# A change to a kernel

A Trainium2 kernel in raw Bass. Each change is traced through the code before it is run; then its result is given, and at the end why.

## The inputs

From the reference program:

~~~python
kernel_name = 'mk_cond_seq_d2_seqx_r4_11c476'
~~~

The reference program's inputs, by name, type and shape:

~~~text
x: float32 [64, 64, 256]
cond_1024: float32 [64, 256]
mask_BxSxSx11_ik0: int32 [64, 64, 64, 11]
L0_cond_W_self: float32 [256, 512]
L0_cond_b_self: float32 [256]
L0_cond_w_bias: float32 [11]
L0_cond_b_bias: float32 []
L0_cond_Wq: float32 [2, 256, 256]
L0_cond_bq: float32 [2, 256]
L0_cond_Wk: float32 [2, 256, 256]
L0_cond_bk: float32 [2, 256]
L0_cond_Wout: float32 [2, 16, 16, 256]
L0_cond_bout: float32 [2, 256]
L1_cond_Wqkv: float32 [256, 768]
L1_cond_bqkv: float32 [768]
L1_cond_Wproj: float32 [256, 256]
L1_cond_bproj: float32 [256]
L1_cond_W1: float32 [256, 1024]
L1_cond_b1: float32 [1024]
L1_cond_W2: float32 [1024, 256]
L1_cond_b2: float32 [256]
L1_cond_Wt: float32 [256, 1536]
L1_cond_bt: float32 [1536]
L1_cond_g1: float32 [256]
L1_cond_be1: float32 [256]
L1_cond_g2: float32 [256]
L1_cond_be2: float32 [256]
~~~

## The kernel

This version passes the check below. Parts that the changes do not touch are left out, as marked.

~~~python
from contextlib import ExitStack
import numpy as np
import concourse.bass as bass
import concourse.mybir as mybir
F32 = mybir.dt.float32
F32R = mybir.dt.float32r
I32 = mybir.dt.int32
ALU = mybir.AluOpType
ACT = mybir.ActivationFunctionType
AX = mybir.AxisListType
NB = 64
N = 64
T = NB * N
M = 20
L = 11
GB = 4
GT = GB * N
NG = NB // GB
NT = 2 * NG
NEG = -9000000000000000.0
EPS = 1e-05
VEC = {}
_at = 0
for _name, _w in (("bself", 2), ("bq0", 2), ("bq1", 2), ("bk0", 2), ("bk1", 2), ("bo0", 2), ("bo1", 2),
                  ("bqkv", 6), ("bproj", 2), ("b1", 8), ("b2", 2), ("bt", 12),
                  ("g1", 2), ("be1", 2), ("g2", 2), ("be2", 2), ("wb", 11), ("bb", 1)):
    VEC[_name] = (_at, _at + _w)
    _at += _w
NV = _at
BLK = (0, 120, 200)
HEADS = ((0, 6), (6, 12), (12, 16))
ROW0 = (0, 0, 40)
MP = 24
WIN = 96
TERMS = ((0, 0), (0, 1), (1, 0))
def build(nc, xT, adj, condT, wS, wL0, wT, wA, wM1, wM2, vecs, ident_in, own_in, outT):
    scratch = nc.dram_tensor("vw_scratch", [NG, MP, 2 * GB * 256], F32)
    scratch = scratch.ap() if hasattr(scratch, "ap") else scratch
    ctx = ExitStack()
    with ctx:
        def sem(name):
            return ctx.enter_context(nc.semaphore(name))
        def sems(name, n):
            return [sem(f"{name}{i}") for i in range(n)]
        PS = ctx.enter_context(nc.psum_tensor("PS", [128, 8, 512], F32))
        def sb(name, shape, dt=F32, on=ctx):
            return on.enter_context(nc.sbuf_tensor(name, shape, dt))
        vec = sb("vec", [128, NV])
        ident = sb("ident", [128, 128])
        ones = sb("ones", [128, 128])
        own = sb("own", [128, 256])
        half = sb("half", [128, 1])
        cT = sb("cT", [128, 2, 64])
        cE = sb("cE", [128, 2, 64])
        TP = sb("TP", [128, 12, 64])
        mA1, mB1, mA2, mB2 = (sb(n, [128, 2, 64]) for n in ("mA1", "mB1", "mA2", "mB2"))
        qb = sb("qb", [128, 2, 64])
        bqs = sb("bqs", [128, 6])
        bo = sb("bo", [128, 2])
        X = sb("X", [128, 2, T])
        wQ = sb("wQ", [128, 2, 1024])
        mx = [sb(f"mx{i}", [128, 2, 16]) for i in range(2)]
        rec = [sb(f"rec{i}", [128, 2, 16]) for i in range(2)]
        st = [sb(f"st{i}", [128, 6]) for i in range(2)]
        mv = [sb(f"mv{i}", [128, 2]) for i in range(2)]
        rs = [sb(f"rs{i}", [128, 1]) for i in range(2)]
        vb = [sb(f"vb{i}", [128, 40]) for i in range(2)]
        cd = [sb(f"cd{i}", [128, 40]) for i in range(2)]
        bias = [[sb(f"bias{g}{i}", [128, 40]) for i in range(2)] for g in range(3)]
        with ExitStack() as on:
# ... lines 71 to 74 left out
            tmp = sb("tmp", [128, 40, L], on=on)
            Vw = sb("Vw", [120, GB, 2, 256], on=on)
            Vr = [sb(f"Vr{i}", [96, 512], on=on) for i in range(2)]
            nzq = [sb(f"nzq{i}", [128, 2, GT], on=on) for i in range(2)]
            Kr = [sb(f"Kr{i}", [128, 4, 80], on=on) for i in range(3)]
            kv = [sb(f"kv{i}", [128, 2, GB, MP], on=on) for i in range(3)]
            sf = [sb(f"sf{i}", [128, 2, GT], on=on) for i in range(3)]
            Q0 = [sb(f"Q0{i}", [128, 2, 2, GT], on=on) for i in range(3)]
            Kd0 = [sb(f"Kd0{i}", [128, 4, GB, 160], on=on) for i in range(3)]
            Vd0 = [sb(f"Vd0{i}", [128, 2, GB, 272], on=on) for i in range(3)]
            t0 = [sb(f"t0{i}", [128, 2, 328], on=on) for i in range(2)]
            PT0 = [sb(f"PT0{i}", [128, 2, 384], on=on) for i in range(2)]
            o0 = [sb(f"o0{i}", [128, 2, 256], on=on) for i in range(2)]
            u0 = [sb(f"u0{i}", [128, 2, 128], on=on) for i in range(2)]
        wt_sb = X[:, :, :].rearrange("p c t -> p (c t)")[:, 5120:8192].rearrange("p (j n) -> p j n", j=2)
        with ExitStack() as on:
            wAr = sb("wAr", [128, 2, 2, 1024], F32R, on=on)
            h1 = [sb(f"h1{i}", [128, 2, 2, GT], F32R, on=on) for i in range(2)]
            xn = [sb(f"xn{i}", [128, 256], on=on) for i in range(2)]
            md = [sb(f"md{i}", [128, 2, 128], on=on) for i in range(2)]
            k1 = [sb(f"k1{i}", [128, 2, GT], on=on) for i in range(2)]
            q1 = [sb(f"q1{i}", [128, 2, GT], on=on) for i in range(3)]
            Kd1 = [sb(f"Kd1{i}", [128, 2, GB, 512], on=on) for i in range(3)]
            Vd1w = [sb(f"Vd1{i}", [128, GB * 272 + 64], on=on) for i in range(3)]
            Vd1 = [x[:, 0:GB * 272].rearrange("p (b k e) -> p b k e", b=GB, e=34) for x in Vd1w]
            y1 = sb("y1", [128, 2, GT], on=on)
            oT = [sb(f"oT{i}", [128, 2, 2, GT], F32R, on=on) for i in range(2)]
            E1 = [sb(f"E1{i}", [128, 2, 512], on=on) for i in range(2)]
            PT1 = [sb(f"PT1{i}", [128, 8, 128], on=on) for i in range(2)]
            o1 = [sb(f"o1{i}", [128, 256], on=on) for i in range(2)]
            oTf = [sb(f"oTf{i}", [128, 2, 128], on=on) for i in range(2)]
        with ExitStack() as on:
# ... lines 107 to 110 left out
            md2 = [sb(f"md2{i}", [128, 2, 128], on=on) for i in range(2)]
            g2 = [sb(f"g2{i}", [128, 2, 8, GT], F32R, on=on) for i in range(2)]
            g32 = [sb(f"g32{i}", [128, 2, GT], on=on) for i in range(2)]
            y2 = sb("y2", [128, 2, GT], on=on)
        wm1, wm2 = wQ, wQ[:, :, :].rearrange("p a (b n) -> p (a b) n", n=256)
        d_c, d_s0, d_s1, d_vec, d_gk, d_gv, d_gq, d_own, d_id, d_t, d_q, d_m1, d_m2, d_out = (
            sem(n) for n in ("d_c", "d_s0", "d_s1", "d_vec", "d_gk", "d_gv", "d_gq", "d_own", "d_id", "d_t", "d_q",
                             "d_m1", "d_m2", "d_out"))
        d_x, d_ad, d_kd0, d_kd1 = sems("d_x", 4), sems("d_ad", 2), sems("d_kd0", 3), sems("d_kd1", 3)
# ... lines 120 to 122 left out
        s_la, s_lb, s_K1, s_Q1, s_V1, s_S1, s_T1, s_O1, s_R1, s_pj = (
            sem(n) for n in ("s_la", "s_lb", "s_K1", "s_Q1", "s_V1", "s_S1", "s_T1", "s_O1", "s_R1", "s_pj"))
# ... lines 125 to 130 left out
        s_wal, s_bs, s_ba, s_be, s_xn, s_md, s_k1, s_m1x, s_d1, s_rc1, s_o1, s_ot, s_y = (
            sem(n) for n in ("s_wal", "s_bs", "s_ba", "s_be", "s_xn", "s_md", "s_k1", "s_m1x", "s_d1", "s_rc1",
                             "s_o1", "s_ot", "s_y"))
        s_w1l, s_w2l, s_bs2, s_ba2, s_be2, s_xn2, s_md2, s_gh, s_gl, s_y2, s_vo = (
            sem(n) for n in ("s_w1l", "s_w2l", "s_bs2", "s_ba2", "s_be2", "s_xn2", "s_md2", "s_gh", "s_gl", "s_y2",
                             "s_vo"))
        s_ce, s_vr, s_q0, s_p, s_pt, s_relu = (sem(n) for n in ("s_ce", "s_vr", "s_q0", "s_p", "s_pt", "s_relu"))
        s_wah, s_zd1, s_hh, s_q1, s_v1, s_e1, s_pt1, s_oh = (
            sem(n) for n in ("s_wah", "s_zd1", "s_hh", "s_q1", "s_v1", "s_e1", "s_pt1", "s_oh"))
# ... lines 140 to 144 left out
        def v(name, c=0, w=1):
            a = VEC[name][0] + c
            return vec[:, a:a + w]
        def spread(ap, n):
            return ap.unsqueeze(len(ap.shape)).to_broadcast([*ap.shape, n])
        def split2(ap, c=2):
            return ap.rearrange("p (c t) -> p c t", c=c)
# ... lines 152 to 155 left out
        def _(e):
# ... lines 157 to 172 left out
            for g in range(NG):
# ... lines 174 to 179 left out
                e.wait_ge(s_vr, g + 1)
                e.dma_start(scratch[g].rearrange("m (b e) -> b m e", b=GB), Vr[g % 2][:, :]).then_inc(d_vr, 16)
                e.wait_ge(d_vr, 16 * (g + 1))
                if g:
                    e.wait_ge(s_vd0, g)
                    e.wait_ge(s_vd1, g)
                e.dma_start(Vw[:, :, :, :].rearrange("r b d e -> r (b d e)"),
                            scratch[g, 0:M, :].unsqueeze(0).to_broadcast([6, M, 2 * GB * 256])).then_inc(d_vw, 16)
                if g + 2 < NG:
                    e.wait_ge(s_bias, 2 * (g + 1))
                    e.dma_start(ad[g % 2][:, :, :], adjv[:, 2 * g + 4:2 * g + 6, :]).then_inc(d_ad[g % 2], 16)
                if 2 <= g < NG - 2:
                    e.wait_ge(s_x1, 2 * (g - 1))
                    e.dma_start(xs[(g + 2) % 4][:, :, :], xTv[:, :, (g + 2) * GT:(g + 3) * GT]
                                ).then_inc(d_x[(g + 2) % 4], 16)
                if g == 1:
                    e.dma_start(wQ[:, :, :], wA).then_inc(d_q, 16)
            e.wait_ge(s_wal, 2)
            e.dma_start(wm1[:, :, :], wM1).then_inc(d_m1, 16)
            for g in range(NG):
                e.wait_ge(s_k1, g + 1)
                e.wait_ge(s_zk1, min(g, 2) + 1)
                e.wait_ge(s_zd1, min(g, 2) + 1)
                for h in range(8):
                    e.dma_start(
                        Kd1[g % 3][16 * h:16 * h + 16, :, :, 64 * h:64 * h + 64].rearrange("p c b k -> p (c b) k"),
                        k1[g % 2][16 * h:16 * h + 16, :, :].rearrange("p c (b k) -> p (c b) k", k=N)
                    ).then_inc(d_kd1[g % 3], 16)
            e.wait_ge(s_w1l, 2)
            e.dma_start(wm2, wM2).then_inc(d_m2, 16)
            for g in range(NG):
                e.wait_ge(s_x3, g + 1)
                tok = slice(g * GT, (g + 1) * GT)
                e.dma_start(outT.rearrange("(c p) t -> p c t", p=128)[:, :, tok], X[:, :, tok]).then_inc(d_out, 16)
            e.wait_ge(d_out, 16 * NG)
        @block.tensor
        def _(e):
            def dense(k, weights, acts, n=GT):
                for c in range(2):
                    for j in range(2):
                        last = e.matmul(PS[:, k, c * n:(c + 1) * n], weights(j, c), acts(j), start=j == 0, stop=j == 1)
                return last
            def product(out, weights, acts, n):
                for j in range(n):
                    for p, q in TERMS:
                        last = e.matmul(out, weights(p, j), acts(q, j), start=j == 0 and p + q == 0,
                                        stop=j == n - 1 and p == 1)
                return last
            def turn(out, x):
                return e.transpose(out, x, ident[:, :])
            e.wait_ge(d_c, 16)
            e.wait_ge(d_s0, 16)
            dense(0, lambda j, c: wSx[:, 2 + j, c * 128:(c + 1) * 128], lambda j: cT[:, j, :], 64).then_inc(s_qbm, 1)
            for g in range(NG + 2):
                if g < NG:
# ... lines 235 to 241 left out
                    e.matmul(PS[:, 0, 0:GT], ones[:, :], x[:, 0, :], start=True, stop=False)
                    e.matmul(PS[:, 0, 0:GT], ones[:, :], x[:, 1, :], start=False, stop=True).then_inc(s_ones, 1)
                    if g:
                        e.wait_ge(s_q0, 2 * g)
                    else:
                        e.wait_ge(d_s1, 16)
                    dense(1, lambda j, c: wSx[:, j, c * 128:(c + 1) * 128], lambda j: x[:, j, :]).then_inc(s_self, 1)
                if g >= 2:
                    for i in range(2):
# ... lines 251 to 319 left out
                def queries(d):
                    if g == 0 and d == 0:
                        e.wait_ge(d_gq, 16)
                    e.wait_ge((s_kr, s_vr)[d], g + 1)
                    dense(d, lambda j, c: wG[:, j, d * 256 + c * 128:d * 256 + (c + 1) * 128],
                          lambda j: sf[g % 3][:, j, :]).then_inc(s_Q, 1)
                if 1 <= g <= NG:
                    weights_turned(0)
# ... lines 328 to 347 left out
            for g in range(NG + 3):
# ... lines 349 to 364 left out
                        a.then_inc(s_la, 1)
                if 1 <= g <= NG:
                    if g == 1:
                        e.wait_ge(s_wal, 2)
                    e.wait_ge(s_hl, 2 * g)
                    if g >= 2:
                        e.wait_ge(s_v1, 2 * (g - 1) - 1)
                    for c in range(2):
                        a = product(PS[:, 2, c * GT:(c + 1) * GT],
                                    lambda p, j: wAr[:, p, j, 256 + c * 128:256 + (c + 1) * 128],
                                    lambda p, j: h1[(g - 1) % 2][:, p, j, :], 2)
                    a.then_inc(s_K1, 1)
                def scores(i):
                    t, s = 2 * (g - 2) + i, (g - 2) % 3
                    for c in range(2):
                        if i == 0 and c == 0:
                            e.wait_ge(s_q1, 2 * (g - 1))
                            e.wait_ge(d_kd1[s], 128 * ((g - 2) // 3 + 1))
                        if i:
                            e.wait_ge(s_d1, 2 * (t - 1) + c + 1)
                        elif t:
                            e.wait_ge(s_ot, t - 1 + c)
                        for b in range(2):
                            a = e.matmul(PS[64 * b:64 * b + 64, 4 + c, :],
                                         q1[s][:, c, (2 * i + b) * N:(2 * i + b + 1) * N], Kd1[s][:, c, 2 * i + b, :],
                                         start=True, stop=True)
                        a.then_inc(s_S1, 1)
                def turned(i):
                    t = 2 * (g - 2) + i
                    for c in range(2):
                        e.wait_ge(s_e1, 2 * t + c + 1)
                        if i:
                            e.wait_ge(s_pt1, 2 * (t - 1) + c + 1)
                        elif g >= 3:
                            e.wait_ge(s_y, 2 * (g - 2))
                        for p in range(4):
                            a = turn(PS[:, 6 + c, p * 128:(p + 1) * 128], E1[i][:, c, p * 128:(p + 1) * 128])
                        a.then_inc(s_T1, 1)
                def values(i):
                    if i == 0:
                        e.wait_ge(s_k1, g)
                    else:
                        e.wait_ge(s_q1, 2 * g)
                    product(PS[:, 2 + i, 0:256], lambda p, j: h1[(g - 1) % 2][:, p, j, i * 128:(i + 1) * 128],
                            lambda p, j: wAr[:, p, j, 512:768], 2).then_inc(s_V1, 1)
                if 2 <= g <= NG + 1:
                    scores(0)
                if 1 <= g <= NG:
                    if g >= 2:
                        e.wait_ge(s_v1, 2 * (g - 1))
                    for c in range(2):
                        a = product(PS[:, 3, c * GT:(c + 1) * GT],
                                    lambda p, j: wAr[:, p, j, c * 128:(c + 1) * 128],
                                    lambda p, j: h1[(g - 1) % 2][:, p, j, :], 2)
                    a.then_inc(s_Q1, 1)
                if g < NG:
# ... lines 421 to 424 left out
                            a = turn(PS[:, i, c * 128:(c + 1) * 128], xn[i][:, c * 128:(c + 1) * 128])
                        a.then_inc(s_lb, 1)
                if 2 <= g <= NG + 1:
                    turned(0)
                    scores(1)
                if 1 <= g <= NG:
                    values(0)
                    values(1)
                if 2 <= g <= NG + 1:
                    s = (g - 2) % 3
                    turned(1)
                    for i in range(2):
                        t = 2 * (g - 2) + i
                        e.wait_ge(s_pt1, 2 * t + 2)
                        e.wait_ge(s_v1, 2 * (g - 2) + i + 1)
                        e.wait_ge(s_d1, 4 * (g - 1))
                        for p in range(8):
                            for b in range(2):
                                lo = 272 * (2 * i + b) + 34 * p
                                a = e.matmul(PS[64 * b:64 * b + 64, 4 + i, 34 * p:34 * p + WIN],
                                             PT1[i][:, p, 64 * b:64 * b + 64], Vd1w[s][:, lo:lo + WIN],
                                             start=True, stop=True)
                        a.then_inc(s_O1, 1)
                    for i in range(2):
                        t = 2 * (g - 2) + i
                        e.wait_ge(s_o1, t + 1)
                        for c in range(2):
# ... lines 452 to 463 left out
                def hidden(m):
                    if m == 0:
                        e.wait_ge(s_hl2, 2 * g)
                        if g == 1:
                            e.wait_ge(s_w1l, 2)
                    if g >= 2:
                        e.wait_ge(s_g, 8 * (g - 2) + m + 2)
                    for c in range(2):
                        a = product(PS[:, 2 + m // 2, c * GT:(c + 1) * GT],
                                    lambda p, j: w1r[:, p, j, (m + c) * 128:(m + c + 1) * 128],
                                    lambda p, j: h2[(g - 1) % 2][:, p, j, :], 2)
                    a.then_inc(s_m1, 1)
                def turn_norm(i):
                    t = 2 * g + i
                    e.wait_ge(s_xn2, t + 1)
                    for c in range(2):
                        a = turn(PS[:, i, c * 128:(c + 1) * 128], xn2[i][:, c * 128:(c + 1) * 128])
                    a.then_inc(s_lb2, 1)
# ... lines 482 to 505 left out
        def _(e):
# ... lines 507 to 527 left out
            e.tensor_scalar(bqs[:, 0:4], v("bq0", 0, 4), 0.25, None, ALU.mult).then_inc(s_setup, 1)
            e.tensor_scalar(bqs[:, 4:6], v("bqkv", 0, 2), 0.25, None, ALU.mult).then_inc(s_setup, 1)
            e.tensor_tensor(bo[:, :], v("bo0", 0, 2), v("bo1", 0, 2), ALU.add).then_inc(s_setup, 1)
            e.wait_ge(s_qbm, 1)
# ... lines 532 to 539 left out
            for s in range(3):
                e.wait_ge(s_zv, s + 1)
                e.tensor_copy(Vd0[s][:, :, :, :].rearrange("p d b (h e) -> p (d b) h e", e=17)[:, :, :, 16],
                              own[:, ::16].unsqueeze(1).to_broadcast([128, 2 * GB, 16])).then_inc(s_tm, 1)
            labels(0)
            for g in range(NG + 2):
# ... lines 546 to 567 left out
                def soften(i):
                    t = 2 * (g - 1) + i
                    t3 = [t0[i][:, d, 0:320].rearrange("p (h m) -> p h m", m=M) for d in range(2)]
                    for d in range(2):
                        e.wait_ge(s_S, 2 * t + d + 1)
                        if d == 0:
                            e.wait_ge(s_bias, t + 1)
                        e.tensor_tensor(t3[d], PS[:, 2 + d, 0:320].rearrange("p (h m) -> p h m", m=M),
                                        bias[(g - 1) % 3][i][:, d * M:(d + 1) * M].unsqueeze(1).to_broadcast([128, 16, M]),
                                        ALU.add).then_inc(s_sb, 1)
                        e.wait_ge(s_sb, 2 * t + d + 1)
                        e.tensor_reduce(mx[i][:, d, :], t3[d], AX.X, ALU.max).then_inc(s_mx, 1)
                def weigh(i):
                    t = 2 * (g - 1) + i
                    for d in range(2):
                        acc = PS[:, 6 + d, 0:272].rearrange("p (h e) -> p h e", e=17)
                        e.wait_ge(s_O, 2 * t + d + 1)
                        e.reciprocal(rec[i][:, d, :], acc[:, :, 16]).then_inc(s_rec, 1)
                        e.wait_ge(s_rec, 2 * t + d + 1)
                        e.tensor_tensor(o0[i][:, d, :].rearrange("p (h e) -> p h e", e=16), acc[:, :, 0:16],
                                        spread(rec[i][:, d, :], 16), ALU.mult).then_inc(s_o, 1)
# ... lines 589 to 591 left out
                if g < NG:
                    e.wait_ge(s_K, g + 1)
                    e.tensor_tensor(Kr[s][:, :, :].rearrange("p c (b m) -> p c b m", m=M),
                                    PS[:, 0, 0:384].rearrange("p (c b m) -> p c b m", c=4, m=MP)[:, :, :, 0:M],
                                    spread(spread(v("bk0", 0, 4), GB), M), ALU.add).then_inc(s_kr, 1)
                if g + 1 < NG:
                    labels(g + 1)
# ... lines 599 to 601 left out
                if g < NG:
# ... lines 603 to 605 left out
                    e.tensor_tensor(Vd0[s][0:120, 1, :, :].rearrange("p b (h e) -> p b h e", e=17)[:, :, :, 0:16],
                                    Vw[:, :, 1, :].rearrange("p b (h e) -> p b h e", e=16),
                                    own[0:120, :].rearrange("p (h e) -> p h e", e=16).unsqueeze(1).to_broadcast(
                                        [120, GB, 16, 16]), ALU.mult).then_inc(s_vd1, 1)
                if g == 1:
                    for h in range(2):
                        e.wait_ge(s_mod, h + 1)
                        e.tensor_tensor(TP[:, 6 * h:6 * h + 6, :], PS[:, 6 + h, 0:384].rearrange("p (c b) -> p c b", c=6),
                                        spread(v("bt", 6 * h, 6), 64), ALU.add).then_inc(s_tp, 1)
                    e.wait_ge(s_tp, 2)
                    for n, (A, B, gn, be, sh) in enumerate(((mA1, mB1, "g1", "be1", 0), (mA2, mB2, "g2", "be2", 6))):
# ... lines 617 to 626 left out
            for j in range(2):
                e.wait_ge(s_wah, j + 1)
                e.tensor_tensor(wAr[:, 1, j, :], wQ[:, j, :], wAr[:, 0, j, :], ALU.subtract).then_inc(s_wal, 1)
            for s in range(3):
                e.wait_ge(s_zd1, s + 1)
                e.memset(Vd1[s][0:64, :, :, 16:17], 1.0).then_inc(s_vo, 1)
                e.memset(Vd1[s][64:128, :, :, 33:34], 1.0).then_inc(s_vo, 1)
            for g in range(NG + 3):
                if g >= 3:
# ... lines 636 to 651 left out
                if 1 <= g <= NG:
                    e.wait_ge(s_K1, g)
                    e.tensor_tensor(k1[(g - 1) % 2][:, :, :], split2(PS[:, 2, :]), spread(v("bqkv", 2, 2), GT),
                                    ALU.add).then_inc(s_k1, 1)
                def soften1(i):
                    t = 2 * (g - 2) + i
                    for c in range(2):
                        S = PS[:, 4 + c, :].rearrange("p (h k) -> p h k", k=N)
                        m = mx[i][:, 0, 8 * c:8 * c + 8]
                        e.wait_ge(s_S1, 2 * t + c + 1)
                        e.tensor_reduce(m, S, AX.X, ALU.max).then_inc(s_m1x, 1)
                        e.wait_ge(s_m1x, 2 * t + c + 1)
                        e.tensor_tensor(E1[i][:, c, :].rearrange("p (h k) -> p h k", k=N), S, spread(m, N),
                                        ALU.subtract).then_inc(s_d1, 1)
                if 2 <= g <= NG + 1:
                    soften1(0)
                if g < NG:
                    for i in range(2):
                        t = 2 * g + i
                        e.wait_ge(s_pw, t + 1)
                        e.tensor_scalar(xn[i][:, :], PS[:, i, 0:256], mv[i][:, 0:1], rs[i][:, 0:1], ALU.subtract,
                                        ALU.mult).then_inc(s_xn, 1)
                    for i in range(2):
                        t, b0 = 2 * g + i, g * GB + 2 * i
                        e.wait_ge(s_lb, t + 1)
                        e.tensor_tensor(md[i][:, :, :].rearrange("p c (b n) -> p c b n", b=2),
                                        PS[:, i, 0:256].rearrange("p (c b n) -> p c b n", c=2, b=2),
                                        spread(mA1[:, :, b0:b0 + 2], N), ALU.mult).then_inc(s_md, 1)
                if 2 <= g <= NG + 1:
                    soften1(1)
                    for i in range(2):
                        t = 2 * (g - 2) + i
# ... lines 684 to 689 left out
                    for i in range(2):
                        t = 2 * (g - 2) + i
                        e.wait_ge(s_R1, t + 1)
                        e.tensor_tensor(oTf[i][:, :, :], split2(PS[:, 4 + i, 0:256]), spread(v("bqkv", 4, 2), 128),
                                        ALU.add).then_inc(s_ot, 1)
            e.wait_ge(s_x2, NG)
            for j in range(2):
# ... lines 697 to 718 left out
                def split_hidden(q):
                    n, at = 4 * (g - 1) + q, g2[(g - 1) % 2]
                    e.wait_ge(s_g, 2 * (n + 1))
                    e.tensor_copy(at[:, 0, 2 * q:2 * q + 2, :], g32[q % 2][:, :, :]).then_inc(s_gh, 1)
                    e.wait_ge(s_gh, n + 1)
                    e.tensor_tensor(at[:, 1, 2 * q:2 * q + 2, :], g32[q % 2][:, :, :], at[:, 0, 2 * q:2 * q + 2, :],
                                    ALU.subtract).then_inc(s_gl, 1)
                def modulate(i):
                    t, b0 = 2 * g + i, g * GB + 2 * i
                    e.wait_ge(s_lb2, t + 1)
                    e.tensor_tensor(md2[i][:, :, :].rearrange("p c (b n) -> p c b n", b=2),
                                    PS[:, i, 0:256].rearrange("p (c b n) -> p c b n", c=2, b=2),
                                    spread(mA2[:, :, b0:b0 + 2], N), ALU.mult).then_inc(s_md2, 1)
# ... lines 732 to 754 left out
        def _(e):
            e.wait_ge(d_c, 16)
            e.activation(cE[:, :, :], cT[:, :, :], ACT.Exp, scale=-1.0).then_inc(s_ce, 1)
            for g in range(NG + 2):
                if g >= 2:
# ... lines 760 to 767 left out
                def exps(i):
                    t = 2 * (g - 1) + i
                    for d in range(2):
                        e.wait_ge(s_sub, 2 * t + d + 1)
                        e.activation(t0[i][:, d, 0:320], t0[i][:, d, 0:320], ACT.Exp).then_inc(s_p, 1)
                def evict(i):
                    t = 2 * (g - 1) + i
                    for d in range(2):
                        e.wait_ge(s_T, 2 * t + d + 1)
                        e.activation(PT0[i][:, d, :], PS[:, 4 + d, 0:384], ACT.Copy).then_inc(s_pt, 1)
                def queries(d):
                    e.wait_ge(s_Q, 2 * g + d + 1)
                    if g == 0:
                        e.wait_ge(s_setup, 5)
                    for c in range(2):
                        a = e.activation(Q0[g % 3][:, d, c, :], PS[:, d, c * GT:(c + 1) * GT], ACT.Identity,
                                         bias=bqs[:, 2 * d + c:2 * d + c + 1], scale=0.25)
                    a.then_inc(s_q0, 1)
                if 1 <= g <= NG:
                    exps(0)
                if g < NG:
                    e.wait_ge(s_V, g + 1)
                    e.activation(Vr[g % 2][:, :], PS[0:96, 1, :], ACT.Copy).then_inc(s_vr, 1)
                if 1 <= g <= NG:
                    exps(1)
                    evict(0)
                if g < NG:
                    queries(0)
                if 1 <= g <= NG:
                    evict(1)
                if g < NG:
                    queries(1)
            e.wait_ge(s_x1, NT)
            e.wait_ge(d_q, 16)
            for j in range(2):
                e.activation(wAr[:, 0, j, :], wQ[:, j, :], ACT.Copy).then_inc(s_wah, 1)
            for s in range(3):
                e.activation(Vd1w[s][:, :], ones[:, 0:1].to_broadcast([128, GB * 272 + 64]), ACT.Copy, scale=0.0)
                e.activation(Kd1[s][:, 1, :, :].rearrange("p b k -> p (b k)"), ones[:, 0:1].to_broadcast([128, GB * 512]),
                             ACT.Copy, scale=0.0).then_inc(s_zd1, 1)
            for g in range(NG + 3):
                def exps1(i):
                    t = 2 * (g - 2) + i
                    for c in range(2):
                        e.wait_ge(s_d1, 2 * t + c + 1)
                        e.activation(E1[i][:, c, :], E1[i][:, c, :], ACT.Exp).then_inc(s_e1, 1)
                def evict1(i):
                    t = 2 * (g - 2) + i
                    for c in range(2):
                        e.wait_ge(s_T1, 2 * t + c + 1)
                        e.activation(PT1[i][:, 4 * c:4 * c + 4, :], PS[:, 6 + c, :].rearrange("p (j t) -> p j t", t=128),
                                     ACT.Copy).then_inc(s_pt1, 1)
                if 2 <= g <= NG + 1:
                    exps1(0)
                if 1 <= g <= NG:
                    e.wait_ge(s_Q1, g)
                    for c in range(2):
                        e.activation(q1[(g - 1) % 3][:, c, :], PS[:, 3, c * GT:(c + 1) * GT], ACT.Identity,
                                     bias=bqs[:, 4 + c:5 + c], scale=0.25).then_inc(s_q1, 1)
                if 2 <= g <= NG + 1:
                    evict1(0)
                if g < NG:
                    for i in range(2):
                        t = 2 * g + i
                        e.wait_ge(s_mb, t + 1)
                        e.activation(h1[g % 2][:, 0, :, i * 128:(i + 1) * 128], md[i][:, :, :], ACT.Copy).then_inc(s_hh, 1)
                if 2 <= g <= NG + 1:
                    exps1(1)
                if 1 <= g <= NG:
                    for i in range(2):
                        e.wait_ge(s_V1, 2 * (g - 1) + i + 1)
                        if g <= 3:
                            e.wait_ge(s_vo, 2 * g)
                        for b in range(2):
                            for eo in range(2):
                                a = e.activation(
                                    Vd1[(g - 1) % 3][64 * eo:64 * eo + 64, 2 * i + b, :, 17 * eo:17 * eo + 16],
                                    PS[64 * b:64 * b + 64, 2 + i, 0:256].rearrange("p (h o e) -> p h o e", o=2, e=16)[
                                        :, :, eo, :], ACT.Copy)
                        a.then_inc(s_v1, 1)
                if 2 <= g <= NG + 1:
                    evict1(1)
                    for i in range(2):
                        t = 2 * (g - 2) + i
                        e.wait_ge(s_ot, t + 1)
                        e.activation(oT[g % 2][:, 0, :, i * 128:(i + 1) * 128], oTf[i][:, :, :], ACT.Copy).then_inc(s_oh, 1)
            e.wait_ge(s_x2, NG)
            e.wait_ge(d_m1, 16)
            for j in range(2):
                e.activation(w1r[:, 0, j, :], wm1[:, j, :], ACT.Copy).then_inc(s_w1h, 1)
            for g in range(NG + 2):
                if g == 1:
                    e.wait_ge(d_m2, 16)
                    for j in range(2):
                        e.activation(w2r[:, 0, 4 * j:4 * j + 4, :], wm2[:, 4 * j:4 * j + 4, :], ACT.Copy).then_inc(s_w2h, 1)
                def gelus(q):
                    n = 4 * (g - 1) + q
                    e.wait_ge(s_m1, n + 1)
                    if n >= 2:
                        e.wait_ge(s_gl, n - 1)
                    for c in range(2):
                        e.activation(g32[q % 2][:, c, :], PS[:, 2 + q, c * GT:(c + 1) * GT], ACT.Gelu,
                                     bias=v("b1", 2 * q + c)).then_inc(s_g, 1)
                def norm_high(i):
                    t = 2 * g + i
                    e.wait_ge(s_mb2, t + 1)
                    e.activation(h2[g % 2][:, 0, :, i * 128:(i + 1) * 128], md2[i][:, :, :], ACT.Copy).then_inc(s_hh2, 1)
                mlp = 1 <= g <= NG
                if mlp:
# ... lines 877 to 887 left out
        def _(e):
            e.memset(half[:, :], -0.5).then_inc(s_pset, 1)
            e.memset(ones[:, :], 1.0).then_inc(s_pset, 1)
            for s in range(3):
                e.memset(Kd0[s][:, :, :, :], 0.0).then_inc(s_zk, 1)
                e.memset(Vd0[s][:, :, :, :], 0.0).then_inc(s_zv, 1)
            for g in range(NG + 2):
# ... lines 895 to 916 left out
                if g < NG:
# ... lines 918 to 920 left out
                    e.tensor_tensor(Vd0[s][0:120, 0, :, :].rearrange("p b (h e) -> p b h e", e=17)[:, :, :, 0:16],
                                    Vw[:, :, 0, :].rearrange("p b (h e) -> p b h e", e=16),
                                    own[0:120, :].rearrange("p (h e) -> p h e", e=16).unsqueeze(1).to_broadcast(
                                        [120, GB, 16, 16]), ALU.mult).then_inc(s_vd0, 1)
            for s in range(3):
                e.memset(Kd1[s][:, 0, :, :], 0.0).then_inc(s_zk1, 1)
            for g in range(NG + 3):
                if g >= 3:
                    tok = slice((g - 3) * GT, (g - 2) * GT)
                    e.wait_ge(s_y, 2 * (g - 2))
                    e.tensor_tensor(X[:, :, tok], X[:, :, tok], y1[:, :, :], ALU.add).then_inc(s_x2, 1)
                if g < NG:
                    for i in range(2):
                        t = 2 * g + i
                        e.wait_ge(s_be, t + 1)
                        e.tensor_tensor(rs[i][:, :], mv[i][:, 1:2], half[:, :], ALU.pow).then_inc(s_pw, 1)
                    for i in range(2):
                        t, b0 = 2 * g + i, g * GB + 2 * i
                        m4 = md[i][:, :, :].rearrange("p c (b n) -> p c b n", b=2)
                        e.wait_ge(s_md, t + 1)
                        e.tensor_tensor(m4, m4, spread(mB1[:, :, b0:b0 + 2], N), ALU.add).then_inc(s_mb, 1)
                        e.wait_ge(s_hh, t + 1)
                        e.tensor_tensor(h1[g % 2][:, 1, :, i * 128:(i + 1) * 128], md[i][:, :, :],
                                        h1[g % 2][:, 0, :, i * 128:(i + 1) * 128], ALU.subtract).then_inc(s_hl, 1)
                if 2 <= g <= NG + 1:
                    for i in range(2):
                        t = 2 * (g - 2) + i
                        e.wait_ge(s_oh, t + 1)
                        e.tensor_tensor(oT[g % 2][:, 1, :, i * 128:(i + 1) * 128], oTf[i][:, :, :],
                                        oT[g % 2][:, 0, :, i * 128:(i + 1) * 128], ALU.subtract).then_inc(s_ol, 1)
            for g in range(NG + 2):
                if g < NG:
# ... lines 953 to 956 left out
                    for i in range(2):
                        t, b0 = 2 * g + i, g * GB + 2 * i
                        m4 = md2[i][:, :, :].rearrange("p c (b n) -> p c b n", b=2)
                        e.wait_ge(s_md2, t + 1)
                        e.tensor_tensor(m4, m4, spread(mB2[:, :, b0:b0 + 2], N), ALU.add).then_inc(s_mb2, 1)
                        e.wait_ge(s_hh2, t + 1)
                        e.tensor_tensor(h2[g % 2][:, 1, :, i * 128:(i + 1) * 128], md2[i][:, :, :],
# ... lines 964 to 968 left out
def kernel(**inputs):
    import concourse.bacc as bacc
    from concourse.bass_utils import run_bass_kernel_spmd
    a = {k: np.asarray(x) for k, x in inputs.items()}
    def chunks(w):
        return np.ascontiguousarray(w.reshape(-1, 128, w.shape[1]).transpose(1, 0, 2))
    def column(b):
        return b.reshape(-1, 128).T
    x = a["x"].reshape(T, 256)
    adj = a["mask_BxSxSx11_ik0"]
    adj2 = np.concatenate([adj[:, :, :M, :].reshape(T, M * L),
                           adj[:, :M, :, :].transpose(0, 2, 1, 3).reshape(T, M * L)], axis=1)
    Wq, Wk, Wo = a["L0_cond_Wq"], a["L0_cond_Wk"], a["L0_cond_Wout"]
    wL0 = np.concatenate([Wq[0].T, Wq[1].T, Wk[0].T, Wk[1].T, Wo[0].reshape(256, 256).T, Wo[1].reshape(256, 256).T],
                         axis=1)
    cols = [column(a["L0_cond_b_self"])]
    for n in ("bq", "bk", "bout"):
        cols += [column(a["L0_cond_" + n][0]), column(a["L0_cond_" + n][1])]
    for n in ("bqkv", "bproj", "b1", "b2", "bt", "g1", "be1", "g2", "be2"):
        cols.append(column(a["L1_cond_" + n]))
    cols.append(np.broadcast_to(a["L0_cond_w_bias"].reshape(1, L), (128, L)))
    cols.append(np.broadcast_to(a["L0_cond_b_bias"].reshape(1, 1), (128, 1)))
    own = np.zeros((128, 256), np.float32)
    for c, (h0, h1) in enumerate(HEADS):
        for h in range(h0, h1):
            row = ROW0[c] + M * (h - h0)
            own[row:row + M, 16 * h:16 * h + 16] = 1.0
    arrays = {
        "xT": x.T, "adj": adj2, "condT": a["cond_1024"].T,
        "wS": chunks(a["L0_cond_W_self"].T), "wL0": chunks(wL0), "wT": chunks(a["L1_cond_Wt"]),
        "wA": chunks(np.concatenate([a["L1_cond_Wqkv"], a["L1_cond_Wproj"]], axis=1)),
        "wM1": chunks(a["L1_cond_W1"]), "wM2": chunks(a["L1_cond_W2"]),
        "vecs": np.concatenate(cols, axis=1), "ident": np.eye(128, dtype=np.float32), "own": own,
    }
    nc = bacc.Bacc("TRN2", target_bir_lowering=False, num_devices=1)
    arrays = {"in_" + k: np.ascontiguousarray(w) for k, w in arrays.items()}
    args = [nc.dram_tensor(k, w.shape, mybir.dt.from_np(w.dtype), kind="ExternalInput").ap() for k, w in arrays.items()]
    outT = nc.dram_tensor("out_0", (256, T), F32, kind="ExternalOutput").ap()
    build(nc, *args, outT)
    r = run_bass_kernel_spmd(nc, [arrays], core_ids=[0])
    return np.ascontiguousarray(r.results[0]["out_0"].T).reshape(NB, N, 256)
~~~

## The check

Each version is built for the chip and then run in the instruction-level simulator with its race detector on. The run must end, and the outputs must be finite and agree with the reference within bounds. A version can fail by a data race, a semaphore race, a deadlock, NaN or inf, wrong values, a read of memory that it has not written, or a refusal by the build. The simulator fills memory that was never written with NaN and refuses most reads of bytes that still belong to an earlier tile.

## Change 1, to the kernel above

~~~diff
--- before.py
+++ after.py
@@ -31,7 +31,6 @@
 HEADS = ((0, 6), (6, 12), (12, 16))
 ROW0 = (0, 0, 40)
 MP = 24
-WIN = 96
 TERMS = ((0, 0), (0, 1), (1, 0))
 def build(nc, xT, adj, condT, wS, wL0, wT, wA, wM1, wM2, vecs, ident_in, own_in, outT):
     scratch = nc.dram_tensor("vw_scratch", [NG, MP, 2 * GB * 256], F32)
@@ -59,6 +58,7 @@
         bo = sb("bo", [128, 2])
         X = sb("X", [128, 2, T])
         wQ = sb("wQ", [128, 2, 1024])
+        wV = sb("wV", [128, 2, 256])
         mx = [sb(f"mx{i}", [128, 2, 16]) for i in range(2)]
         rec = [sb(f"rec{i}", [128, 2, 16]) for i in range(2)]
         st = [sb(f"st{i}", [128, 6]) for i in range(2)]
@@ -91,12 +91,11 @@
             wAr = sb("wAr", [128, 2, 2, 1024], F32R, on=on)
             h1 = [sb(f"h1{i}", [128, 2, 2, GT], F32R, on=on) for i in range(2)]
             xn = [sb(f"xn{i}", [128, 256], on=on) for i in range(2)]
-            md = [sb(f"md{i}", [128, 2, 128], on=on) for i in range(2)]
+            md = [sb(f"md{i}", [128, 2, 128], on=on) for i in range(4)]
             k1 = [sb(f"k1{i}", [128, 2, GT], on=on) for i in range(2)]
             q1 = [sb(f"q1{i}", [128, 2, GT], on=on) for i in range(3)]
-            Kd1 = [sb(f"Kd1{i}", [128, 2, GB, 512], on=on) for i in range(3)]
-            Vd1w = [sb(f"Vd1{i}", [128, GB * 272 + 64], on=on) for i in range(3)]
-            Vd1 = [x[:, 0:GB * 272].rearrange("p (b k e) -> p b k e", b=GB, e=34) for x in Vd1w]
+            Kd1 = [sb(f"Kd1{i}", [128, 2, GB, 256], on=on) for i in range(3)]
+            Vd1 = [sb(f"Vd1{i}", [128, GB, 8, 34], on=on) for i in range(3)]
             y1 = sb("y1", [128, 2, GT], on=on)
             oT = [sb(f"oT{i}", [128, 2, 2, GT], F32R, on=on) for i in range(2)]
             E1 = [sb(f"E1{i}", [128, 2, 512], on=on) for i in range(2)]
@@ -194,6 +193,7 @@
                                 ).then_inc(d_x[(g + 2) % 4], 16)
                 if g == 1:
                     e.dma_start(wQ[:, :, :], wA).then_inc(d_q, 16)
+                    e.dma_start(wV[:, :, :], wA[:, :, 512:768]).then_inc(d_q, 16)
             e.wait_ge(s_wal, 2)
             e.dma_start(wm1[:, :, :], wM1).then_inc(d_m1, 16)
             for g in range(NG):
@@ -202,7 +202,7 @@
                 e.wait_ge(s_zd1, min(g, 2) + 1)
                 for h in range(8):
                     e.dma_start(
-                        Kd1[g % 3][16 * h:16 * h + 16, :, :, 64 * h:64 * h + 64].rearrange("p c b k -> p (c b) k"),
+                        Kd1[g % 3][16 * h:16 * h + 16, :, :, 64 * (h % 4):64 * (h % 4) + 64].rearrange("p c b k -> p (c b) k"),
                         k1[g % 2][16 * h:16 * h + 16, :, :].rearrange("p c (b k) -> p (c b) k", k=N)
                     ).then_inc(d_kd1[g % 3], 16)
             e.wait_ge(s_w1l, 2)
@@ -368,7 +368,7 @@
                         e.wait_ge(s_wal, 2)
                     e.wait_ge(s_hl, 2 * g)
                     if g >= 2:
-                        e.wait_ge(s_v1, 2 * (g - 1) - 1)
+                        e.wait_ge(s_v1, g - 1)
                     for c in range(2):
                         a = product(PS[:, 2, c * GT:(c + 1) * GT],
                                     lambda p, j: wAr[:, p, j, 256 + c * 128:256 + (c + 1) * 128],
@@ -376,19 +376,20 @@
                     a.then_inc(s_K1, 1)
                 def scores(i):
                     t, s = 2 * (g - 2) + i, (g - 2) % 3
-                    for c in range(2):
-                        if i == 0 and c == 0:
-                            e.wait_ge(s_q1, 2 * (g - 1))
-                            e.wait_ge(d_kd1[s], 128 * ((g - 2) // 3 + 1))
-                        if i:
-                            e.wait_ge(s_d1, 2 * (t - 1) + c + 1)
-                        elif t:
-                            e.wait_ge(s_ot, t - 1 + c)
+                    if i == 0:
+                        e.wait_ge(s_q1, 2 * (g - 1))
+                        e.wait_ge(d_kd1[s], 128 * ((g - 2) // 3 + 1))
+                    if i:
+                        e.wait_ge(s_d1, 2 * t)
+                    elif t:
+                        e.wait_ge(s_ot, t)
+                    for c in range(2):
                         for b in range(2):
-                            a = e.matmul(PS[64 * b:64 * b + 64, 4 + c, :],
-                                         q1[s][:, c, (2 * i + b) * N:(2 * i + b + 1) * N], Kd1[s][:, c, 2 * i + b, :],
-                                         start=True, stop=True)
-                        a.then_inc(s_S1, 1)
+                            for r in range(2):
+                                a = e.matmul(PS[64 * b:64 * b + 64, 4 + r, c * 256:(c + 1) * 256],
+                                             q1[s][64 * r:64 * r + 64, c, (2 * i + b) * N:(2 * i + b + 1) * N],
+                                             Kd1[s][64 * r:64 * r + 64, c, 2 * i + b, :], start=True, stop=True)
+                    a.then_inc(s_S1, 1)
                 def turned(i):
                     t = 2 * (g - 2) + i
                     for c in range(2):
@@ -400,18 +401,20 @@
                         for p in range(4):
                             a = turn(PS[:, 6 + c, p * 128:(p + 1) * 128], E1[i][:, c, p * 128:(p + 1) * 128])
                         a.then_inc(s_T1, 1)
-                def values(i):
-                    if i == 0:
-                        e.wait_ge(s_k1, g)
-                    else:
-                        e.wait_ge(s_q1, 2 * g)
-                    product(PS[:, 2 + i, 0:256], lambda p, j: h1[(g - 1) % 2][:, p, j, i * 128:(i + 1) * 128],
-                            lambda p, j: wAr[:, p, j, 512:768], 2).then_inc(s_V1, 1)
+                def values():
+                    e.wait_ge(s_k1, g)
+                    for b in range(GB):
+                        for j in range(2):
+                            for o in range(2):
+                                a = e.matmul(PS[64 * o:64 * o + 64, 2, b * 128:(b + 1) * 128],
+                                             md[(2 * (g - 1) + b // 2) % 4][:, j, (b % 2) * N:(b % 2 + 1) * N],
+                                             wV[:, j, o * 128:(o + 1) * 128], start=j == 0, stop=j == 1)
+                    a.then_inc(s_V1, 1)
                 if 2 <= g <= NG + 1:
                     scores(0)
                 if 1 <= g <= NG:
                     if g >= 2:
-                        e.wait_ge(s_v1, 2 * (g - 1))
+                        e.wait_ge(s_q1, 2 * (g - 1))
                     for c in range(2):
                         a = product(PS[:, 3, c * GT:(c + 1) * GT],
                                     lambda p, j: wAr[:, p, j, c * 128:(c + 1) * 128],
@@ -428,21 +431,19 @@
                     turned(0)
                     scores(1)
                 if 1 <= g <= NG:
-                    values(0)
-                    values(1)
+                    values()
                 if 2 <= g <= NG + 1:
                     s = (g - 2) % 3
                     turned(1)
                     for i in range(2):
                         t = 2 * (g - 2) + i
                         e.wait_ge(s_pt1, 2 * t + 2)
-                        e.wait_ge(s_v1, 2 * (g - 2) + i + 1)
+                        e.wait_ge(s_v1, g - 1)
                         e.wait_ge(s_d1, 4 * (g - 1))
                         for p in range(8):
                             for b in range(2):
-                                lo = 272 * (2 * i + b) + 34 * p
-                                a = e.matmul(PS[64 * b:64 * b + 64, 4 + i, 34 * p:34 * p + WIN],
-                                             PT1[i][:, p, 64 * b:64 * b + 64], Vd1w[s][:, lo:lo + WIN],
+                                a = e.matmul(PS[64 * b:64 * b + 64, 4 + i, 34 * p:34 * p + 34],
+                                             PT1[i][:, p, 64 * b:64 * b + 64], Vd1[s][:, 2 * i + b, p, :],
                                              start=True, stop=True)
                         a.then_inc(s_O1, 1)
                     for i in range(2):
@@ -658,7 +659,7 @@
                     for c in range(2):
                         S = PS[:, 4 + c, :].rearrange("p (h k) -> p h k", k=N)
                         m = mx[i][:, 0, 8 * c:8 * c + 8]
-                        e.wait_ge(s_S1, 2 * t + c + 1)
+                        e.wait_ge(s_S1, t + 1)
                         e.tensor_reduce(m, S, AX.X, ALU.max).then_inc(s_m1x, 1)
                         e.wait_ge(s_m1x, 2 * t + c + 1)
                         e.tensor_tensor(E1[i][:, c, :].rearrange("p (h k) -> p h k", k=N), S, spread(m, N),
@@ -674,7 +675,7 @@
                     for i in range(2):
                         t, b0 = 2 * g + i, g * GB + 2 * i
                         e.wait_ge(s_lb, t + 1)
-                        e.tensor_tensor(md[i][:, :, :].rearrange("p c (b n) -> p c b n", b=2),
+                        e.tensor_tensor(md[t % 4][:, :, :].rearrange("p c (b n) -> p c b n", b=2),
                                         PS[:, i, 0:256].rearrange("p (c b n) -> p c b n", c=2, b=2),
                                         spread(mA1[:, :, b0:b0 + 2], N), ALU.mult).then_inc(s_md, 1)
                 if 2 <= g <= NG + 1:
@@ -798,12 +799,13 @@
                 if g < NG:
                     queries(1)
             e.wait_ge(s_x1, NT)
-            e.wait_ge(d_q, 16)
+            e.wait_ge(d_q, 32)
             for j in range(2):
                 e.activation(wAr[:, 0, j, :], wQ[:, j, :], ACT.Copy).then_inc(s_wah, 1)
             for s in range(3):
-                e.activation(Vd1w[s][:, :], ones[:, 0:1].to_broadcast([128, GB * 272 + 64]), ACT.Copy, scale=0.0)
-                e.activation(Kd1[s][:, 1, :, :].rearrange("p b k -> p (b k)"), ones[:, 0:1].to_broadcast([128, GB * 512]),
+                e.activation(Vd1[s][:, :, :, :].rearrange("p b k e -> p (b k e)"), ones[:, 0:1].to_broadcast([128, GB * 272]),
+                             ACT.Copy, scale=0.0)
+                e.activation(Kd1[s][:, 1, :, :].rearrange("p b k -> p (b k)"), ones[:, 0:1].to_broadcast([128, GB * 256]),
                              ACT.Copy, scale=0.0).then_inc(s_zd1, 1)
             for g in range(NG + 3):
                 def exps1(i):
@@ -830,21 +832,19 @@
                     for i in range(2):
                         t = 2 * g + i
                         e.wait_ge(s_mb, t + 1)
-                        e.activation(h1[g % 2][:, 0, :, i * 128:(i + 1) * 128], md[i][:, :, :], ACT.Copy).then_inc(s_hh, 1)
+                        e.activation(h1[g % 2][:, 0, :, i * 128:(i + 1) * 128], md[t % 4][:, :, :], ACT.Copy).then_inc(s_hh, 1)
                 if 2 <= g <= NG + 1:
                     exps1(1)
                 if 1 <= g <= NG:
-                    for i in range(2):
-                        e.wait_ge(s_V1, 2 * (g - 1) + i + 1)
-                        if g <= 3:
-                            e.wait_ge(s_vo, 2 * g)
-                        for b in range(2):
-                            for eo in range(2):
-                                a = e.activation(
-                                    Vd1[(g - 1) % 3][64 * eo:64 * eo + 64, 2 * i + b, :, 17 * eo:17 * eo + 16],
-                                    PS[64 * b:64 * b + 64, 2 + i, 0:256].rearrange("p (h o e) -> p h o e", o=2, e=16)[
-                                        :, :, eo, :], ACT.Copy)
-                        a.then_inc(s_v1, 1)
+                    e.wait_ge(s_V1, g)
+                    if g <= 3:
+                        e.wait_ge(s_vo, 2 * g)
+                    for o in range(2):
+                        rows = slice(64 * o, 64 * o + 64)
+                        a = e.activation(
+                            Vd1[(g - 1) % 3][rows, :, :, :].rearrange("p b k e -> p (b k) e")[:, :, 17 * o:17 * o + 16],
+                            PS[rows, 2, :].rearrange("p (k e) -> p k e", e=16), ACT.Copy)
+                    a.then_inc(s_v1, 1)
                 if 2 <= g <= NG + 1:
                     evict1(1)
                     for i in range(2):
@@ -936,11 +936,11 @@
                         e.tensor_tensor(rs[i][:, :], mv[i][:, 1:2], half[:, :], ALU.pow).then_inc(s_pw, 1)
                     for i in range(2):
                         t, b0 = 2 * g + i, g * GB + 2 * i
-                        m4 = md[i][:, :, :].rearrange("p c (b n) -> p c b n", b=2)
+                        m4 = md[t % 4][:, :, :].rearrange("p c (b n) -> p c b n", b=2)
                         e.wait_ge(s_md, t + 1)
                         e.tensor_tensor(m4, m4, spread(mB1[:, :, b0:b0 + 2], N), ALU.add).then_inc(s_mb, 1)
                         e.wait_ge(s_hh, t + 1)
-                        e.tensor_tensor(h1[g % 2][:, 1, :, i * 128:(i + 1) * 128], md[i][:, :, :],
+                        e.tensor_tensor(h1[g % 2][:, 1, :, i * 128:(i + 1) * 128], md[t % 4][:, :, :],
                                         h1[g % 2][:, 0, :, i * 128:(i + 1) * 128], ALU.subtract).then_inc(s_hl, 1)
                 if 2 <= g <= NG + 1:
                     for i in range(2):
@@ -984,7 +984,15 @@
     cols = [column(a["L0_cond_b_self"])]
     for n in ("bq", "bk", "bout"):
         cols += [column(a["L0_cond_" + n][0]), column(a["L0_cond_" + n][1])]
-    for n in ("bqkv", "bproj", "b1", "b2", "bt", "g1", "be1", "g2", "be2"):
+    def heads(w):
+        return w.reshape(-1, 2, 2, 4, 16).transpose(0, 2, 1, 3, 4).reshape(-1, 256)
+    Wqkv = a["L1_cond_Wqkv"]
+    Wqkv = np.concatenate([heads(Wqkv[:, 0:256]), heads(Wqkv[:, 256:512]),
+                           Wqkv[:, 512:768].reshape(256, 8, 2, 16).transpose(0, 2, 1, 3).reshape(256, 256)], axis=1)
+    bqkv = a["L1_cond_bqkv"]
+    bqkv = np.concatenate([heads(bqkv[0:256]).reshape(256), heads(bqkv[256:512]).reshape(256), bqkv[512:768]])
+    cols.append(column(bqkv))
+    for n in ("bproj", "b1", "b2", "bt", "g1", "be1", "g2", "be2"):
         cols.append(column(a["L1_cond_" + n]))
     cols.append(np.broadcast_to(a["L0_cond_w_bias"].reshape(1, L), (128, L)))
     cols.append(np.broadcast_to(a["L0_cond_b_bias"].reshape(1, 1), (128, 1)))
@@ -996,7 +1004,7 @@
     arrays = {
         "xT": x.T, "adj": adj2, "condT": a["cond_1024"].T,
         "wS": chunks(a["L0_cond_W_self"].T), "wL0": chunks(wL0), "wT": chunks(a["L1_cond_Wt"]),
-        "wA": chunks(np.concatenate([a["L1_cond_Wqkv"], a["L1_cond_Wproj"]], axis=1)),
+        "wA": chunks(np.concatenate([Wqkv, a["L1_cond_Wproj"]], axis=1)),
         "wM1": chunks(a["L1_cond_W1"]), "wM2": chunks(a["L1_cond_W2"]),
         "vecs": np.concatenate(cols, axis=1), "ident": np.eye(128, dtype=np.float32), "own": own,
     }
~~~

### Trace

1. The diff, hunk by hunk:
   - `WIN` goes. `wV` [128,2,256] is added to the base area, and `md` goes from 2 to 4 buffers.
   - `Kd1` narrows from 512 to 256. `Vd1w` with its padding becomes `Vd1` [128,4,8,34].
   - A second DMA on `d_q` fills `wV`. The `Kd1` DMA column becomes `64*(h%4)`.
   - The K wait on `s_v1` becomes `g-1`. `scores` uses 64-row tiles into bank 4+r, with one `s_S1` per tile.
   - `values()` multiplies `md` by `wV` into bank 2 only. The Q product waits on `s_q1`, and the O product is 34 wide.
   - DVE: `s_S1` wait `t+1`, `md[t % 4]`. ACT: `d_q` wait 32, new zero fills, `md[t % 4]`, new V eviction. Pool: `md[t % 4]`.
   - Host: Q, K and V columns and the Q, K biases are permuted.

2. Space. `wV` adds 2048 bytes in every phase. Phase two adds 2048 for `md` and loses 3·8192 for `Kd1` and 768 for padding, so it shrinks. In phase one the printed buffers are 54188 base (with `wV`) plus 117088. The left-out lines hold `xs`, `ad`, `wSx` and `wG`; their uses suggest about 31.6 KB, giving roughly 203 KB against about 212,800 bytes. The margin is near 10 KB, so space is not the problem.

3. Phase overlays move. Do new overlaps lack an order? Relative to the base end, and with that estimate for the left-out buffers, `Kd1` now spans 40960 to 65536, inside its old span 38912 to 88064. The Pool memsets of `[:, 0]` hit parts of `Vw`, `Vr`, `nzq`, `Kr` and `sf`. These are buffers of layer 0, consumed before the final `X` update; the Pool lines that make that update are left out. The other writers follow `s_x1 >= NT` on ACT, directly or through `s_zd1`, `s_wah` or later data. Phase-three writes follow `s_x2 >= NG`, whose last increment needs `y1`, hence the last projection and everything on PE before it. No printed line leaves an overlap open.

4. `wV` load. Both DMAs increment `d_q`, and the printed wait is 32, the full total, so partial counts from one cannot satisfy it for the other. PE reads `wV` in `values()` at g=1 after `s_wal >= 2`, which follows `s_wah`, which follows ACT's `d_q >= 32`. No later DMA targets `wV`, while `wQ` is reused. The bytes are written before the first read.

5. Head order on the host. `heads` takes head 8a+4b+d to chunk b, position 4a+d. The k1 partition block h=4a+d goes to `Kd1` rows 16h, columns 64d. With r=a, bank 4+r, columns `c*256+64d`, holds head 8r+4c+d. Index 4c+d inside bank 4+r is therefore natural order, which `E1[i][:, r]` and the transposes expect. Example: r=1, c=0, d=2 gives head 10 at bank 5, column 128. `bqs` and the K bias come from the permuted `bqkv`; the V bias stays natural and is added to natural `oTf`.

6. Score operands. `q1` and `Kd1` both start at partition 64r, the output at 64b, so the tile is (64r, 64b), allowed by the Trainium skill's TensorE page. Could two row tiles meet in one bank? r=0 writes only bank 4 and r=1 only bank 5. The PSUM page's hazard, different row tiles in one bank × quadrant, does not arise. The c=1 `start` clears bits for c=0, but every product is complete in one matmul, so nothing accumulates afterwards.

7. Score waits. At g=2, t=0 needs no wait on `s_ot` or `s_d1`. At g=3, i=0, t=2: `s_ot >= 2` means both `oTf` reads of banks 4 and 5 are over. For i=1, t=3: `s_d1 >= 6` covers tiles 0 to 2, two each. At g=17, i=1, t=31: 62, likewise. One `s_S1` increment per tile matches `t+1` for both c on DVE, and PE matmuls complete in order.

8. `Kd1` fill. Pool zeroes c=0 and ACT zeroes c=1, with 4·256 elements matching the broadcast. The DMA waits on `s_zk1` and `s_zd1`. The (c b) merge has strides 1024 and 256, which is regular. Count 128 per group is unchanged. Off-diagonal blocks stay zero.

9. V product. For b=3 at g=1: `md[(0+1)%4]`, columns 64 to 127, into bank 2 columns 384 to 511. Each o writes its own pair of quadrants, and j=0, j=1 accumulate with o interleaved. The o=1 start clears only quadrants 2 and 3, so the o=0 sum survives. The next b starts after both groups are finished. Operands are both F32. Columns `o*128 + 16k` hold head 2k+o after the host permutation, and rows 64o are the same batch's 64 tokens.

10. V eviction. ACT reads rows 64o of bank 2 as 32 blocks of 16, writing (b k) at columns 17o. That matches parity rows in `PT1`. Ones at columns 16 and 33 come from `s_vo >= 2g` for g=1,2,3. The other quarter of each 34-wide block is zero from the fill, so both denominators are right. The fill is 1088 elements, the whole tensor.

11. Bank 2 and 3 counts. K at g=2 waits `s_v1 >= 1`, the single increment of g=1; at g=16 it waits 15. `values()` waits `s_k1 >= g`, so DVE has read K. Q at g waits `s_q1 >= 2(g-1)`, exactly ACT's two reads per trip; bank 3 has no V user any more. O at g=2 waits `s_v1 >= 1`, group 0, and at g=17 waits 16, the last value. No count exceeds its total.

12. `md` lifetime. Is the modulated value complete? K at g waits `s_hl >= 2g`, after Pool's shift addition, before `values()`. Group 0 uses slots 0, 1, group 1 slots 2, 3, and group 2 rewrites 0, 1. That DVE write waits on `s_lb` for t=4, incremented by a transpose at PE trip 2, after `values()` of trip 1 and after the trip-2 K product. The K product there waited `s_hl >= 4`, covering ACT and Pool readers. Thus reuse is ordered.

13. `Vd1` reuse: ACT at g=4 rewrites slot 0, after `s_V1 >= 4`, issued on PE behind the group-0 O products of trip 2. The O output `34p:34p+34` covers 0 to 271 once each, and the `16`/`33` denominators are written. Left-out lines could use `WIN`; the printed ones do not.

14. Deadlock. Trip g on PE: K, scores(0), Q, transposes, turned(0), scores(1), values. ACT's V eviction follows exps1(1), needing scores(1), which PE issues before `values()`. No PE wait before `values()` needs the same trip's `s_v1`; O needs only the previous trip's. The cycle does not form.

15. Weighing: no fault is found. The riskiest new access is PE reading `md` in `values()` one trip late, closed by four slots with the `s_lb` wait. The residual risk is in unseen lines and shifted overlays. The forecast is a pass.

Verdict before the run: it passes the check (chance of passing: 88 in 100).

### Result

The version passed the check. It also gave the right result on a Trainium2 chip.

## Why change 1 passed

A near version failed with a data race:

~~~text
RaceCondition: Single-core race (core 0)
READ(wQ) without proper synchronization with prior op WRITE(wQ) that updates d_m1 to 16, but this READ only waited on d_m1 >= 0. The prior op is SDMA packets on HWDGE queue of SP (qSPDynamicHW) engines 0,1,2,3,4,5,6,7,8,9,10,11,12,13,14,15 (#203 on engine 0).
Prior Instruction I-376 :  SP DMACopy wait:S[s_wal]>=2 out=[dt.float32@wQ_set:[[2048, 128], [1, 2048]]] in=[dt.float32@in_wM1_set:[[2048, 128], [1, 2048]]] queue=qSPDynamicHW mode=Copy oob_is_err=True cce_op=AluOpType.bypass single_packet=False ant_dge_precooked=True  update:S[d_m1]+=16
[cut]
~~~

From that version to this one:

~~~diff
--- before.py
+++ after.py
@@ -59,4 +59,5 @@
         X = sb("X", [128, 2, T])
         wQ = sb("wQ", [128, 2, 1024])
+        wV = sb("wV", [128, 2, 256])
         mx = [sb(f"mx{i}", [128, 2, 16]) for i in range(2)]
         rec = [sb(f"rec{i}", [128, 2, 16]) for i in range(2)]
@@ -193,4 +194,5 @@
                 if g == 1:
                     e.dma_start(wQ[:, :, :], wA).then_inc(d_q, 16)
+                    e.dma_start(wV[:, :, :], wA[:, :, 512:768]).then_inc(d_q, 16)
             e.wait_ge(s_wal, 2)
             e.dma_start(wm1[:, :, :], wM1).then_inc(d_m1, 16)
@@ -407,5 +409,5 @@
                                 a = e.matmul(PS[64 * o:64 * o + 64, 2, b * 128:(b + 1) * 128],
                                              md[(2 * (g - 1) + b // 2) % 4][:, j, (b % 2) * N:(b % 2 + 1) * N],
-                                             wQ[:, j, 512 + o * 128:512 + (o + 1) * 128], start=j == 0, stop=j == 1)
+                                             wV[:, j, o * 128:(o + 1) * 128], start=j == 0, stop=j == 1)
                     a.then_inc(s_V1, 1)
                 if 2 <= g <= NG + 1:
@@ -798,5 +800,5 @@
                     queries(1)
             e.wait_ge(s_x1, NT)
-            e.wait_ge(d_q, 16)
+            e.wait_ge(d_q, 32)
             for j in range(2):
                 e.activation(wAr[:, 0, j, :], wQ[:, j, :], ACT.Copy).then_inc(s_wah, 1)
~~~

The place most likely to break was the V weights. `values()` now multiplies unsplit `md`, so it needs unsplit weights in all 16 trips. In the near version it read `wQ[:, j, 512 + o * 128:...]`. But `wm1` is `wQ`: SP waits only for `s_wal >= 2`, meaning `wAr` is built, then runs `e.dma_start(wm1[:, :, :], wM1)`. Nothing makes that load wait for PE's reads, and no PE wait orders those of trip 1 against it.

The message names this DMA (I-376, `wait:S[s_wal]>=2`, `update:S[d_m1]+=16`) and a READ of `wQ` that had waited on `d_m1 >= 0`. The reader is cut off; it is likely the `values()` matmul.

Here `values()` reads `wV`, which no printed line writes again. Its load shares `d_q` with that of `wQ`; ACT waits for 32, the full total, so neither load's partial count can pass for both. PE inherits that through `s_wah` and `s_wal >= 2` before its first read. The deciding rule, that a DMA may reload a buffer which an engine reads only once its last reader is known to be finished, comes from the code and the message. The DMA page supports waiting for the full count.

In the kernel before the change, `values` read the copy in `wAr`, so reloading `wQ` was safe. On a chip the near version could multiply by W1 data; not run.

The trace in hindsight. The forecast was right. Step 4 decided it: `d_q` at 32, the chain to PE, and "No later DMA targets `wV`, while `wQ` is reused". Step 15 ranked `md` reuse as riskiest; the near version failed at `wQ` instead, though step 4 had closed that place.

One false detail, in step 10: "The other quarter of each 34-wide block is zero". In each half of the rows, 17 of the 34 columns are zero, so half the block. The conclusion stands.

Recounted and correct: 54188, 117088, `Kd1` at 40960 to 65536, `s_d1` 62, `s_v1` 15 and 16.

Step 2 estimated left-out buffers, and step 3 rested on that estimate and on unseen lines. The pass settles both doubts for the build and the simulator; the chip run gave the right result.

To carry over. When a change makes a later loop read a staging buffer directly instead of its converted copy, look for an alias that reloads the buffer and check that the reload waits for the new reader. If two loads in flight together share one semaphore, check that the wait asks for their full sum.
